# A change to a kernel

A Trainium2 kernel in raw Bass. Each change is traced through the code before it is run; then its result is given, and at the end why.

## The inputs

From the reference program:

~~~python
kernel_name = 'mk_conv_seq_d4_conv_nhwc512_r4_fe2bd6'
~~~

The reference program's inputs, by name, type and shape:

~~~text
x: float32 [8, 16, 16, 128]
L0_conv_Wq: float32 [128, 16]
L0_conv_bq: float32 [16]
L0_conv_Wk: float32 [128, 16]
L0_conv_bk: float32 [16]
L0_conv_Wv: float32 [128, 128]
L0_conv_bv: float32 [128]
L0_conv_gamma: float32 [1]
L1_conv_w1: float32 [2, 8, 16, 16]
L1_conv_b1: float32 [2, 8, 16]
L1_conv_w2: float32 [2, 8, 16, 16]
L1_conv_b2: float32 [2, 8, 16]
L2_conv_Wq: float32 [128, 16]
L2_conv_bq: float32 [16]
L2_conv_Wk: float32 [128, 16]
L2_conv_bk: float32 [16]
L2_conv_Wv: float32 [128, 128]
L2_conv_bv: float32 [128]
L2_conv_gamma: float32 [1]
L3_conv_gn_gamma: float32 [128]
L3_conv_gn_beta: float32 [128]
L3_conv_wq: float32 [128, 128]
L3_conv_bq: float32 [128]
L3_conv_wk: float32 [128, 128]
L3_conv_bk: float32 [128]
L3_conv_wv: float32 [128, 128]
L3_conv_bv: float32 [128]
L3_conv_wo: float32 [128, 128]
L3_conv_bo: float32 [128]
~~~

## The kernel

This version passes the check below. Parts that the changes do not touch are left out, as marked.

~~~python
from collections import namedtuple
from contextlib import ExitStack
import numpy as np
import concourse.bass as bass
from concourse import mybir
BATCH, HEIGHT, WIDTH, C = 8, 16, 16, 128
TOKENS = HEIGHT * WIDTH
TILE = 128
TILES = TOKENS // TILE
LAYERS = 4
MIXER, NORMED = 1, 3
CQ = C // 8
CV = C + 1
# ... lines 14 to 24 left out
HALF = (TILE // 2 + FIXED // 2, TILE // 2)
SUMS = sum(HALF)
FREQ = 2 * SUMS
def frequency_orders():
    pairs, backward = [], []
    for rows in ROWS:
        fixed, first, second = [], [], []
        for h in rows:
            for v in range(WIDTH):
# ... lines 34 to 36 left out
                elif partner not in first:
                    first.append((h, v))
                    second.append(partner)
        f = len(fixed) // 2
        a = fixed[:f] + first + fixed[f:]
# ... lines 42 to 45 left out
def shape_constants():
# ... lines 47 to 53 left out
    for rows, (first, second), order in zip(ROWS, pairs, backward_order):
# ... lines 55 to 58 left out
        forward += [(table(first) + table(second)) / 2, (table(first) - table(second)) / 2]
# ... lines 60 to 68 left out
CONSTANT_WIDTHS = [C, FREQ, TILES * TILE, C, C]
Job = namedtuple("Job", "layer image")
JOBS = [Job(layer, image) for layer in range(LAYERS) for image in range(BATCH)]
JOBS.insert(NORMED * BATCH, None)
SLOTS = len(JOBS) + 1
LAST = JOBS[-1]
def job_at(slot, back):
    return JOBS[slot - back] if 0 <= slot - back < len(JOBS) else None
def attends(job):
    return job is not None and job.layer != MIXER
def mixes(job):
    return job is not None and job.layer == MIXER
def scales(job):
    return attends(job) and job.layer > MIXER
def is_plain(job):
    return attends(job) and job.layer != NORMED
def by_age(now, plain, normed):
    if is_plain(job_at(now, plain)):
# ... lines 87 to 92 stand in the diff
    before = job.layer - (job.layer > MIXER)
    return (0 if mixes(job) else before * BATCH) + job.image + 1
PREPARED = {5: ["mixer0", "mixer1"], 7: ["mixer2", "mixer3"], 19: ["weights3", "values3"],
            21: ["bias3"]}
PAIR = 2
def completed_pair(job):
    if job is None or job.layer != NORMED - 1 or job.image % PAIR != PAIR - 1:
        return None
    return job.image // PAIR
HC = C // 2
HC = C // 2
GROUP = 32
GROUPED = C // GROUP
COLUMNS = ["b1k", "b1n", "b2k", "b2n", "gn_gamma", "gn_beta", "bq3", "bv3",
           "gamma0", "gamma2", "bq0", "bk0", "bq2", "bk2"]
def prepared_until(slot):
    return sum(len(names) for now, names in PREPARED.items() if now <= slot)
def build(nc, x_rows_d, x_t_d, ident_columns_d, constants_d, plain_d, values0_d, values_d,
# ... lines 111 to 115 left out
    with ctx:
        def sb(name, shape):
            return ctx.enter_context(nc.sbuf_tensor(name, shape, fp32))
        def sem(name):
            return ctx.enter_context(nc.semaphore(name))
        ident_columns = sb("ident_columns", [C, C + len(COLUMNS)])
        ident = ident_columns[:, 0:C]
        column = {n: ident_columns[:, C + k:C + k + 1] for k, n in enumerate(COLUMNS)}
        constants = sb("constants", [C, sum(CONSTANT_WIDTHS)])
        at, views = 0, {}
        for name, width in zip(CONSTANTS, CONSTANT_WIDTHS):
            views[name] = constants[:, at:at + width]
            at += width
# ... lines 129 to 143 left out
        second = sb("second", [C, 2, HC])
        y_bias = sb("y_bias", [C, 2])
        minus_half = sb("minus_half", [C, 1])
        warm_up = sb("warm_up", [C, TOKENS])
        act_warm = sb("act_warm", [C, 1])
        xt_in = sb("xt_in", [C, BATCH, TOKENS])
        rows = sb("rows", [TILE, BATCH, TILES, C])
        stream = sb("stream", [C, BATCH, TOKENS])
        normed = sb("normed", [C, 4, TOKENS])
        u = sb("u", [C, 2, TILES, TILE])
        qk = sb("qk", [C, 2, 2, PAIR, TILE])
        v = sb("v", [TILE, BATCH, TILES, CV])
        negated = sb("negated", [TILE, 2, TILES, TOKENS])
        lowest = sb("lowest", [TILE, 2, TILES])
        probs = sb("probs", [TILE, 2, TILES, TOKENS])
        total = sb("total", [TILE, 2, TILES])
        inverse = sb("inverse", [TILE, 4, TILES])
        probs_t = sb("probs_t", [TILE, 2, TILES, TOKENS])
# ... lines 162 to 168 stand in the diff
        turned = sb("turned", [C, 2, TOKENS])
        stats = sb("stats", [C, BATCH, 2, 3])
        mean_sum = sb("mean_sum", [C, BATCH])
        group_mean = sb("group_mean", [C, BATCH])
        deviation = sb("deviation", [C, BATCH, 2])
        square = sb("square", [C, BATCH, 2])
        inner = sb("inner", [C, BATCH, 2])
        spreads = sb("spreads", [C, BATCH, 2])
        spread = sb("spread", [C, BATCH])
        group_var = sb("group_var", [C, BATCH])
# ... lines 179 to 182 left out
        banks = ctx.enter_context(nc.psum_tensor("banks", [128, 8, 512], fp32))
        def half(job):
            return job.image % 2
        QUARTER_BANKS = [0, 1, 6, 7]
        def energy_bank(job):
            return banks[:, half(job), :]
        def energy_quarter(job, group):
            at = half(job) * TILE
            return banks[:, QUARTER_BANKS[group], at:at + TILE]
        def energy_pair(job, tile):
            at, column_at = QUARTER_BANKS[2 * tile], half(job) * TILE
            return banks[:, at:at + 2, column_at:column_at + TILE]
        u_bank, z_bank = banks[:, 2, 0:TOKENS], banks[:, 2, 0:FREQ]
# ... lines 196 to 214 stand in the diff
        def last_mixed_bank(tile):
            return banks[:, 0 if tile else 2, 0:TILE]
        ident_loaded = sem("ident_loaded")
        plain_loaded = sem("plain_loaded")
        values0_loaded = sem("values0_loaded")
        values_loaded = sem("values_loaded")
        blocks_loaded = sem("blocks_loaded")
        constants_loaded = sem("constants_loaded")
        layer3_loaded = sem("layer3_loaded")
        xt_loaded = [sem(f"xt_loaded{k}") for k in range(len(XT_LOADS))]
# ... lines 225 to 238 left out
        mixer_ready = sem("mixer_ready")
        pool_constants = sem("pool_constants")
        u_psum, u_ready = sem("u_psum"), sem("u_ready")
        v_psum, v_ready = sem("v_psum"), sem("v_ready")
        energy_psum, negated_ready = sem("energy_psum"), sem("negated_ready")
        probs_ready, inverse_ready = sem("probs_ready"), sem("inverse_ready")
        scaled_ready = sem("scaled_ready")
        probs_t_psum, probs_t_ready = sem("probs_t_psum"), sem("probs_t_ready")
        mixed_psum = sem("mixed_psum")
        layer_done = {n: sem(f"layer_done{n}") for n in range(LAYERS)}
# ... lines 249 to 255 stand in the diff
        stats_ready, mean_sum_ready = sem("stats_ready"), sem("mean_sum_ready")
        group_mean_psum, group_mean_ready = sem("group_mean_psum"), sem("group_mean_ready")
        spread_steps, spread_ready = sem("spread_steps"), sem("spread_ready")
        variance_psum, group_var_ready = sem("variance_psum"), sem("group_var_ready")
        scale_steps, normed_ready = sem("scale_steps"), sem("normed_ready")
        def channels_first(job):
            if job.layer == 0:
                return xt_in[:, job.image, :]
            if job.layer == NORMED:
                return normed[:, job.image % 4, :]
            return stream[:, job.image, :]
        def wait_channels_first(engine, job):
            if job.layer == 0:
                engine.wait_ge(xt_loaded[[e > job.image for _, e in XT_LOADS].index(True)], 16)
            elif job.layer == NORMED:
                engine.wait_ge(normed_ready, job.image + 1)
            else:
                engine.wait_ge(layer_done[MIXER], job.image + 1)
        def strided(t, start, step, length):
            at = t[:, start:start + 1]
            return bass.AP(at.tensor, at.offset, [list(at.ap[0]), [step, 2], [1, length]])
        def flat(t):
            return t.rearrange("p t k -> p (t k)")
        def halves(columns):
            return columns.rearrange("p (a b) -> p a b", a=2)
        block = ctx.enter_context(nc.Block())
        def load_xt(engine, k):
            begin, end = XT_LOADS[k]
            engine.dma_start(flat(xt_in[:, begin:end]),
                             x_t_d[:, begin * TOKENS:end * TOKENS]).then_inc(xt_loaded[k], 16)
        def load_x(engine, k):
            begin, end = X_LOADS[k]
            at = TILES * C
            engine.dma_start(rows[:, begin:end].rearrange("p b t c -> p (b t c)"),
                             x_rows_d[:, begin * at:end * at]).then_inc(x_loaded[k], 16)
        def store(engine, i, at, tokens):
            engine.dma_start(out[:, i, at:at + tokens],
                             stream[:, i, at:at + tokens]).then_inc(stored, 16)
        @block.sync
        def _(sp):
# ... lines 296 to 300 left out
            for i in range(BATCH - 1):
                sp.wait_ge(layer_done[NORMED], i + 1)
                store(sp, i, 0, TOKENS)
# ... lines 304 to 307 left out
        def _(pool):
            def attention_rows():
                pool.wait_ge(ident_loaded, 16)
                for row, name in ((bq3_rows, "bq3"), (bv3_rows, "bv3")):
                    pool.tensor_copy(row[:, :], column[name].to_broadcast([C, C])).then_inc(
                        rows3_ready, 1)
            def mixer_matrices():
                pool.wait_ge(blocks_loaded, 16)
                pool.tensor_tensor(sum_dif[:, 0], blocks[:, 0, 1:3], blocks[:, 1, 1:3],
                                   ALU.add).then_inc(halves_made, 1)
# ... lines 318 to 333 left out
                pool.tensor_tensor(i_plus_b[:, :], diagonal[:, 1, 1], ident,
                                   ALU.add).then_inc(diagonal_ready, 1)
            def scale_probs(job):
                at = job.image % 4
                for tile in range(TILES):
                    pool.wait_ge(inverse_ready, (nth(job) - 1) * TILES + tile + 1)
                    pool.tensor_tensor(probs[:, half(job), tile, :], probs[:, half(job), tile, :],
                                       inverse[:, at, tile:tile + 1].to_broadcast([TILE, TOKENS]),
                                       ALU.mult).then_inc(scaled_ready, 1)
            def channel_spreads(pair):
                this = slice(pair * PAIR, (pair + 1) * PAIR)
# ... lines 345 to 350 left out
                pool.tensor_scalar(inner[:, this], stats[:, this, :, 2], 2.0 / TOKENS, None,
# ... lines 352 to 356 left out
                pool.tensor_tensor(spreads[:, this], square[:, this], inner[:, this],
                                   ALU.add).then_inc(spread_steps, 1)
                pool.wait_ge(spread_steps, steps + 4)
                pool.tensor_tensor(spread[:, this], spreads[:, this, 0], spreads[:, this, 1],
                                   ALU.add).then_inc(spread_ready, 1)
            def norm_scales(pair):
                this = slice(pair * PAIR, (pair + 1) * PAIR)
# ... lines 364 to 369 left out
                pool.tensor_tensor(gn_scale[:, this], rstd[:, this],
                                   column["gn_gamma"].to_broadcast([C, PAIR]),
                                   ALU.mult).then_inc(scale_steps, 1)
                pool.wait_ge(scale_steps, steps + 2)
                pool.tensor_tensor(gn_product[:, this], gn_scale[:, this], group_mean[:, this],
                                   ALU.mult).then_inc(scale_steps, 1)
                pool.wait_ge(scale_steps, steps + 3)
                pool.tensor_tensor(gn_shift[:, this],
                                   column["gn_beta"].to_broadcast([C, PAIR]),
                                   gn_product[:, this], ALU.subtract).then_inc(scale_steps, 1)
# ... lines 380 to 393 stand in the diff
                if i >= 4:
                    pool.wait_ge(energy_psum, nth(job) - 4)
                pool.tensor_scalar(normed[:, i % 4, :], stream[:, i, :], gn_scale[:, i:i + 1],
                                   gn_shift[:, i:i + 1], ALU.mult, ALU.add).then_inc(
                                       normed_ready, 1)
            def slot(now):
                this, ahead, weighed = job_at(now, 0), job_at(now, -1), by_age(now, 2, 1)
                scale_pair = completed_pair(job_at(now, 6))
                spread_pair = completed_pair(job_at(now, 5))
                if ahead is not None and ahead.layer == NORMED:
# ... lines 404 to 410 left out
                if mixes(this):
# ... lines 412 to 419 left out
        def _(pe):
# ... lines 421 to 425 left out
            def prepare(name, k):
# ... lines 427 to 430 left out
                if name == "weights3":
# ... lines 432 to 434 left out
                    mm = small_products(b, layer3[:, 0:C], layer3[:, C:2 * C + 1], column["bq3"],
                                        bq3_rows[:, :])
                elif name == "values3":
                    mm = nc.tensor.matmul(b[:, 0:C], wv_t, wo, start=True, stop=True)
                elif name == "bias3":
                    mm = nc.tensor.matmul(b[:, 0:C], bv3_rows[:, :], wo, start=True, stop=True)
                elif name == "mixer0":
                    pe.wait_ge(diagonal_ready, 7)
                    mm = nc.tensor.matmul(b[:, 0:C], cas, diagonal[:, 0, 0], start=True, stop=True)
                elif name == "mixer1":
                    mm = nc.tensor.matmul(b[:, 0:C], cas, diagonal[:, 1, 0], start=True, stop=True)
                elif name == "mixer2":
                    mm = nc.tensor.matmul(b[:, 0:C], a2_t, i_plus_b[:, :], start=True, stop=True)
                else:
                    nc.tensor.matmul(b[:, 0:C], b2_t, i_plus_b[:, :], start=True, stop=False)
                    nc.tensor.matmul(b[:, 0:C], ident, a2, start=False, stop=True)
                    mm = nc.tensor.matmul(b[:, C:C + 1], i_plus_b[:, :], column["b2k"],
                                          start=True, stop=True)
                mm.then_inc(strip_psum, 1)
# ... lines 454 to 461 left out
            def project_pair(job, now):
                if prepared_until(now):
                    pe.wait_ge(strip_taken, prepared_until(now))
                if job == Job(MIXER + 1, 0):
                    pe.wait_ge(z_ready, BATCH)
                elif job.image > 0:
                    pe.wait_ge(u_ready, nth(job) - 1)
                for i in range(PAIR):
                    wait_channels_first(pe, Job(job.layer, job.image + i))
                    source = channels_first(Job(job.layer, job.image + i))
                    for which in range(2):
                        for group in range(GROUPED):
                            tile = group % TILES if which else group // TILES
                            at = group * GROUP
                            mm = nc.tensor.matmul(
                                qk_bank[at:at + GROUP, which, i],
                                plain[:, job.layer // 2, which],
                                source[:, tile * TILE:(tile + 1) * TILE], start=True, stop=True)
                mm.then_inc(u_psum, PAIR)
            def project_v(job):
# ... lines 482 to 485 left out
                for tile in range(TILES):
                    mm = nc.tensor.matmul(value_bank[:, tile * CV:(tile + 1) * CV],
                                          channels_first(job)[:, tile * TILE:(tile + 1) * TILE],
                                          vw[NORMED][:, :], start=True, stop=True)
                mm.then_inc(v_psum, 1)
            def values_of_pair(job):
                if job.image == 0:
                    pe.wait_ge(weights_ready[job.layer], 2)
                if job == Job(MIXER + 1, 0):
                    pe.wait_ge(first_ready, BATCH)
                elif job.image > 0:
# ... lines 497 to 499 left out
                for i in range(PAIR):
                    source = channels_first(Job(job.layer, job.image + i))
                    for tile in range(TILES):
                        mm = nc.tensor.matmul(plain_value_bank[:, i, tile],
                                              source[:, tile * TILE:(tile + 1) * TILE],
                                              vw[job.layer][:, 0:C], start=True, stop=True)
                mm.then_inc(v_psum, PAIR)
            def energies(job):
                pe.wait_ge(u_ready, nth(job))
                if job.image == 0:
                    pe.wait_ge(negated_ready, (nth(job) - 1) * TILES)
                for tile in range(TILES):
                    mm = nc.tensor.matmul(
                        energy_bank(job)[:, tile * TOKENS:(tile + 1) * TOKENS],
                        u[:, half(job), tile, :], channels_first(job), start=True, stop=True)
                mm.then_inc(energy_psum, 1)
# ... lines 516 to 522 stand in the diff
                at = job.image // PAIR % 2
                for i in range(PAIR):
                    for group in range(GROUPED):
                        own = slice(group * GROUP, group * GROUP + CQ)
                        mm = nc.tensor.matmul(
                            energy_quarter(Job(job.layer, job.image + i), group),
                            qk[own, at, 0, i], qk[own, at, 1, i], start=True, stop=True)
                mm.then_inc(energy_psum, PAIR)
            def transpose_probs(job):
                if job == JOBS[0]:
# ... lines 533 to 537 left out
                for tile in range(TILES):
                    pe.wait_ge(ready, before + tile + 1)
                    for m in range(TILES):
                        at = m * TOKENS + tile * TILE
                        mm = nc.tensor.transpose(
                            probs_t_bank[:, at:at + TILE],
                            probs[:, half(job), tile, m * TILE:(m + 1) * TILE], ident)
                mm.then_inc(probs_t_psum, 1)
            def mix_values(job):
# ... lines 547 to 549 left out
                if i > 0:
                    pe.wait_ge(layer_done[n], i)
                elif n == NORMED:
                    pe.wait_ge(layer_done[n - 1], BATCH)
                elif n == MIXER + 1:
                    pe.wait_ge(layer_done[MIXER], BATCH)
                values_of = v[:, i]
                if n == 0:
                    for tile in range(TILES):
                        for m in range(TILES):
                            mm = nc.tensor.matmul(
                                mixed_bank[:, tile * C:(tile + 1) * C],
                                probs_t[:, half(job), m, tile * TILE:(tile + 1) * TILE],
                                values_of[:, m, 0:C], start=(m == 0), stop=(m == TILES - 1))
                else:
                    for m in range(TILES):
                        mm = nc.tensor.matmul(mixed_bank, values_of[:, m, 0:C],
                                              probs_t[:, half(job), m, :],
                                              start=(m == 0), stop=(m == TILES - 1))
                mm.then_inc(mixed_psum, 1)
            def transpose_last(tile):
# ... lines 571 to 573 left out
                for m in range(TILES):
                    mm = nc.tensor.transpose(
                        last_turned_bank(tile)[:, m],
                        probs[:, half(LAST), tile, m * TILE:(m + 1) * TILE], ident)
                mm.then_inc(last_turned_psum, 1)
            def transpose_next_to_last():
# ... lines 580 to 583 left out
                for tile in range(TILES):
                    for m in range(TILES):
                        at = m * TOKENS + tile * TILE
                        mm = nc.tensor.transpose(
                            next_to_last_turned_bank[:, at:at + TILE],
                            probs[:, half(job), tile, m * TILE:(m + 1) * TILE], ident)
                mm.then_inc(probs_t_psum, 1)
            def mix_next_to_last():
# ... lines 592 to 594 left out
                for m in range(TILES):
                    mm = nc.tensor.matmul(next_to_last_mixed_bank, v[:, job.image, m, 0:C],
                                          probs_t[:, half(job), m, :],
                                          start=(m == 0), stop=(m == TILES - 1))
                mm.then_inc(next_to_last_mixed, 1)
            def mix_last(tile):
# ... lines 601 to 603 left out
                for m in range(TILES):
                    mm = nc.tensor.matmul(
# ... lines 606 to 608 left out
                mm.then_inc(last_mixed, 1)
            def forward_tokens(job):
                i = job.image
                pe.wait_ge(layer_done[0], i + 1)
# ... lines 613 to 616 left out
                sums_and_differences = halves(z_bank)
                at = 0
                for tile in range(TILES):
                    pairs = HALF[tile]
                    mm = nc.tensor.matmul(sums_and_differences[:, :, at:at + pairs],
                                          rows[:, i, tile, :],
                                          halves(views["forward"][:, 2 * at:2 * (at + pairs)]),
                                          start=True, stop=True)
                    at += pairs
                mm.then_inc(z_psum, 1)
            def first_product(job):
                i = job.image
                pe.wait_ge(z_ready, i + 1)
                if i == 0:
                    pe.wait_ge(mixer_ready, 2)
                    pe.wait_ge(v_ready, BATCH)
                else:
                    pe.wait_ge(first_ready, i)
                b = w_bank
                nc.tensor.matmul(b[:, 0:SUMS], mixer[:, 0], z[:, half(job), 0:SUMS],
                                 start=True, stop=True)
                nc.tensor.matmul(b[:, SUMS:FREQ], mixer[:, 1], z[:, half(job), SUMS:FREQ],
                                 start=True, stop=True).then_inc(w_psum, 1)
# ... lines 640 to 646 stand in the diff
                    pe.wait_ge(negated_ready, BATCH * TILES)
                else:
                    pe.wait_ge(y_ready, i - 1)
                skip = FIXED // 2
                for tile, (at, step) in enumerate(((0, SUMS + skip), (HALF[0], SUMS))):
                    for side in range(2):
# ... lines 653 to 684 stand in the diff
                    at = TOKENS + tile * TILE
                    nc.tensor.transpose(result_bank(job)[:, at:at + TILE], rows[:, i, tile, :],
                                        ident)
            def backward_tokens(job):
                i = job.image
                pe.wait_ge(g_ready, i + 1)
                for tile in range(TILES):
                    mm = nc.tensor.matmul(result_bank(job)[:, tile * TILE:(tile + 1) * TILE],
                                          g[:, half(job), tile, :],
                                          views["backward"][:, tile * TILE:(tile + 1) * TILE],
                                          start=True, stop=True)
                mm.then_inc(back_psum, 1)
            def group_means(pair):
# ... lines 698 to 700 left out
                elif pair > 2:
                    pe.wait_ge(group_mean_ready, pair)
                nc.tensor.matmul(mean_bank(pair), views["half_average"],
                                 mean_sum[:, pair * PAIR:(pair + 1) * PAIR],
                                 start=True, stop=True).then_inc(group_mean_psum, 1)
            def group_variances(pair):
                pe.wait_ge(spread_ready, pair + 1)
                if pair == 0:
                    pe.wait_ge(u_ready, 2 * BATCH)
                else:
                    pe.wait_ge(negated_ready, 2 * BATCH * TILES)
                    pe.wait_ge(group_var_ready, pair)
                nc.tensor.matmul(variance_bank(pair), views["half_average"],
# ... lines 714 to 721 stand in the diff
                    forward_tokens(this)
                if attends(back1) and not is_plain(back1) and back1 != LAST:
                    energies(back1)
                if plain_pair(this):
                    project_pair(this, now)
                if attends(this) and not is_plain(this):
                    project_u(this)
                if plain_pair(back1):
                    values_of_pair(back1)
                if mean_pair is not None:
                    group_means(mean_pair)
                if variance_pair is not None:
                    group_variances(variance_pair)
                if now in PREPARED:
# ... lines 736 to 748 stand in the diff
                if attends(this) and not is_plain(this):
# ... lines 750 to 758 stand in the diff
            for _ in range(WARM_UP):
                nc.tensor.matmul(banks[:, 0, 0:TOKENS], warm_up[:, 0:C], warm_up[:, :],
                                 start=True, stop=True)
            pe.wait_ge(plain_loaded, 16)
            for now in range(len(JOBS)):
                slot(now)
            transpose_next_to_last()
            mix_values(JOBS[-3])
            mix_next_to_last()
            for tile in range(TILES):
# ... lines 769 to 772 left out
        def _(act):
            def move_u(job):
                act.wait_ge(u_psum, nth(job))
                nc.scalar.activation(flat(u[:, half(job)]), u_bank, ACT.Identity,
                                     bias=uw[:, C:C + 1]).then_inc(u_ready, 1)
            def move_pair(job):
                act.wait_ge(u_psum, nth(job) + PAIR - 1)
                for which, name in enumerate(("bq", "bk")):
                    move = nc.scalar.activation(
                        qk[:, job.image // PAIR % 2, which], qk_bank[:, which], ACT.Identity,
                        bias=column[f"{name}{job.layer}"])
                move.then_inc(u_ready, PAIR)
            def exponents(job):
                for tile in range(TILES):
                    act.wait_ge(negated_ready, (nth(job) - 1) * TILES + tile + 1)
                    if tile == 0 and nth(job) > 2:
                        act.wait_ge(inverse_ready, (nth(job) - 2) * TILES)
                    nc.scalar.activation(probs[:, half(job), tile, :], negated[:, half(job), tile, :],
                                         ACT.Exp, bias=lowest[:, half(job), tile:tile + 1],
# ... lines 792 to 794 left out
            def move_probs(job):
                act.wait_ge(probs_t_psum, nth(job))
                nc.scalar.activation(flat(probs_t[:, half(job)]), probs_t_bank,
                                     ACT.Copy).then_inc(probs_t_ready, 1)
            def move_z(job):
                act.wait_ge(z_psum, job.image + 1)
                nc.scalar.activation(z[:, half(job)], z_bank, ACT.Copy).then_inc(z_ready, 1)
            def move_of_sums(job):
                act.wait_ge(w_psum, job.image + 1)
                nc.scalar.activation(of_sums[:, half(job)], w_bank[:, 0:SUMS],
                                     ACT.Copy).then_inc(of_sums_ready, 1)
            def shrink_top(job):
                act.wait_ge(y_psum, job.image + 1)
                nc.scalar.activation(y_top[:, half(job)], y_bank(job), ACT.Relu,
# ... lines 809 to 840 stand in the diff
            act.dma_start(values0[:, :], values0_d).then_inc(values0_loaded, 16)
            act.wait_ge(ident_loaded, 16)
            for now in range(SLOTS):
                slot(now)
                if now == 0:
                    load_x(act, 0)
                    act.dma_start(values[:, :], values_d).then_inc(values_loaded, 16)
                    load_x(act, 1)
                if now == 3:
                    act.dma_start(layer3[:, :], layer3_d).then_inc(layer3_loaded, 16)
# ... lines 851 to 858 left out
        def _(dve):
# ... lines 860 to 866 left out
            def gated_values(n):
                loaded = values0 if n == 0 else values
                gamma = column["gamma0" if n == 0 else "gamma2"]
# ... lines 870 to 874 left out
            def take_prepared(name, k, made):
# ... lines 876 to 879 left out
                elif name == "values3":
                    nc.vector.tensor_copy(vw[3][:, 0:C], b[:, 0:C]).then_inc(weights_ready[3], 1)
                elif name == "bias3":
                    dve.wait_ge(values_loaded, 16)
                    nc.vector.tensor_tensor(vb[3][:, 0:C], b[:, 0:C], values[:, 2 * C:3 * C],
                                            ALU.add).then_inc(weights_ready[3], 1)
                else:
# ... lines 887 to 889 left out
                    else:
                        at = (k - 2) * HC
                        nc.vector.tensor_copy(second[at:at + HC, 0], b[0:HC, 0:HC])
                        nc.vector.tensor_copy(second[at:at + HC, 1], b[HC:C, HC:C]).then_inc(
                            mixer_ready, 1)
                if name == "mixer3":
                    for k, sign in ((0, -1.0), (1, 1.0)):
                        nc.vector.tensor_scalar(y_bias[:, k:k + 1], b[:, C:C + 1], column["b2n"],
                                                sign * SHRINK, ALU.add, ALU.add).then_inc(
# ... lines 899 to 904 left out
            def move_v(job):
# ... lines 906 to 908 left out
                nc.vector.tensor_tensor(
                    v[:, job.image], value_bank.rearrange("p (t k) -> p t k", t=TILES),
                    vb[NORMED][:, :].unsqueeze(1).to_broadcast([TILE, TILES, CV]),
                    ALU.add).then_inc(v_ready, 1)
            def move_pair_of_v(job):
# ... lines 914 to 917 left out
                nc.vector.tensor_tensor(
# ... lines 919 to 921 left out
                    ALU.add).then_inc(v_ready, PAIR)
            def negate_energies(job):
# ... lines 924 to 926 left out
                for tile in range(TILES):
                    if is_plain(job):
                        nc.vector.tensor_scalar(
                            negated[:, half(job), tile, :].rearrange("p (t k) -> p t k", t=TILES),
                            energy_pair(job, tile), -1.0, FMAX, ALU.mult, ALU.min,
                            accum_out=lowest[:, half(job), tile:tile + 1]).then_inc(
                                negated_ready, 1)
                        continue
                    nc.vector.tensor_scalar(
                        negated[:, half(job), tile, :],
                        energy_bank(job)[:, tile * TOKENS:(tile + 1) * TOKENS],
                        v[:, job.image, tile, C:CV], FMAX, ALU.subtract, ALU.min,
                        accum_out=lowest[:, half(job), tile:tile + 1]).then_inc(negated_ready, 1)
# ... lines 940 to 944 left out
            def add_residual(job):
                n, i = job
                dve.wait_ge(mixed_psum, nth(job))
                if n == 0:
# ... lines 949 to 951 left out
                    for tile in range(TILES):
                        add = nc.vector.scalar_tensor_tensor(
                            rows[:, i, tile, :], mixed_bank[:, tile * C:(tile + 1) * C],
                            inverse[:, i % 4, tile:tile + 1], rows[:, i, tile, :], ALU.mult,
                            ALU.add)
                else:
                    if n == NORMED:
                        dve.wait_ge(normed_ready, i + 1)
                    add = nc.vector.tensor_tensor(stream[:, i, :], mixed_bank,
                                                  stream[:, i, :], ALU.add)
                add.then_inc(layer_done[n], 1)
            def copy_next_to_last():
                dve.wait_ge(probs_t_psum, nth(LAST) - 1)
                nc.vector.tensor_copy(flat(probs_t[:, half(JOBS[-2])]),
                                      next_to_last_turned_bank).then_inc(next_to_last_copied, 1)
            def add_next_to_last_residual():
                dve.wait_ge(next_to_last_mixed, 1)
                own = stream[:, JOBS[-2].image, :]
                nc.vector.tensor_tensor(own, next_to_last_mixed_bank, own, ALU.add).then_inc(
                    layer_done[NORMED], 1)
# ... lines 972 to 977 left out
            def add_last_residual(tile):
                dve.wait_ge(last_mixed, tile + 1)
                own = stream[:, LAST.image, tile * TILE:(tile + 1) * TILE]
                nc.vector.tensor_tensor(own, last_mixed_bank(tile), own, ALU.add).then_inc(
                    last_done, 1)
            def channel_stats(job):
                i = job.image
                dve.wait_ge(layer_done[NORMED - 1], i + 1)
                nc.vector.bn_stats(stats[:, i].rearrange("p e s -> p (e s)"),
                                   stream[:, i, :]).then_inc(stats_ready, 1)
            def sum_means(pair):
                this = slice(pair * PAIR, (pair + 1) * PAIR)
                dve.wait_ge(stats_ready, (pair + 1) * PAIR)
                nc.vector.tensor_tensor(mean_sum[:, this], stats[:, this, 0, 1],
                                        stats[:, this, 1, 1], ALU.add).then_inc(mean_sum_ready, 1)
            def move_means(pair):
                dve.wait_ge(group_mean_psum, pair + 1)
                nc.vector.tensor_copy(group_mean[:, pair * PAIR:(pair + 1) * PAIR],
                                      mean_bank(pair)).then_inc(group_mean_ready, 1)
            def shifted_variance(pair):
                dve.wait_ge(variance_psum, pair + 1)
                nc.vector.tensor_scalar(group_var[:, pair * PAIR:(pair + 1) * PAIR],
                                        variance_bank(pair), EPS, None,
                                        ALU.add).then_inc(group_var_ready, 1)
            def shrink(job):
                i = job.image
# ... lines 1004 to 1009 stand in the diff
            def partners_results(job):
# ... lines 1011 to 1017 stand in the diff
                nc.vector.tensor_tensor(first[:, half(job), SUMS:FREQ], of_sums[:, half(job)],
                                        of_differences, ALU.subtract).then_inc(first_ready, 1)
# ... lines 1020 to 1030 stand in the diff
                i = job.image
                dve.wait_ge(back_psum, i + 1)
                dve.wait_ge(turned_ready, i + 1)
                nc.vector.tensor_tensor(stream[:, i, :], result_bank(job)[:, 0:TOKENS],
# ... lines 1035 to 1041 stand in the diff
                    negate_energies(weighed)
                if plain_pair(back1):
                    move_pair_of_v(back1)
                if moved_pair is not None:
                    move_means(moved_pair)
                if shifted_pair is not None:
                    shifted_variance(shifted_pair)
                for k, name in enumerate(PREPARED.get(now, [])):
                    take_prepared(name, k, prepared_until(now))
                if weighed is not None:
                    invert_total(weighed, 0)
                if plain_pair(weighed):
# ... lines 1054 to 1060 stand in the diff
                if weighed is not None and not plain_pair(weighed):
                    invert_total(weighed, 1)
                if mixes(this):
                    partners_results(this)
                    activate(this)
                if mixed is not None and mixed.layer == NORMED - 1:
# ... lines 1067 to 1074 stand in the diff
                    negate_energies(this)
                if now == 6:
                    gated_values(2)
            nc.vector.memset(warm_up[:, :], 0.0).then_inc(warm_up_ready, 1)
            dve.wait_ge(ident_loaded, 16)
            gated_values(0)
            for now in range(len(JOBS)):
                slot(now)
            copy_next_to_last()
            for tile in range(TILES):
# ... lines 1085 to 1090 left out
def kernel(**inputs):
# ... lines 1092 to 1097 left out
    def grouped(bias):
        return np.tile(np.pad(bias, (0, GROUP - CQ)), GROUPED)
    def rows(bias):
        return np.broadcast_to(bias[None, :], (C, C))
# ... lines 1102 to 1130 left out
    out = nc.dram_tensor("out", (C, BATCH, TOKENS), mybir.dt.float32,
# ... lines 1132 to 1136 left out
~~~

## The check

Each version is built for the chip and then run in the instruction-level simulator with its race detector on. The run must end, and the outputs must be finite and agree with the reference within bounds. A version can fail by a data race, a semaphore race, a deadlock, NaN or inf, wrong values, a read of memory that it has not written, or a refusal by the build. The simulator fills memory that was never written with NaN and refuses most reads of bytes that still belong to an earlier tile.

## Change 1, to the kernel above

~~~diff
--- before.py
+++ after.py
@@ -87,6 +87,10 @@
         return job_at(now, plain)
     last = job_at(now, normed)
     return last if last is not None and last.layer == NORMED else None
+def shares_g_bank(job):
+    return job.image >= BATCH - 3
+def mixed_pair(job):
+    return mixes(job) and job.image % PAIR == PAIR - 1
 def plain_pair(job):
     return is_plain(job) and job.image % PAIR == 0
 def nth(job):
@@ -162,7 +166,7 @@
         z = sb("z", [C, 2, FREQ])
         of_sums = sb("of_sums", [C, 2, SUMS])
         first = sb("first", [C, 2, FREQ])
-        hidden = sb("hidden", [C, 2, 2, FREQ])
+        hidden = sb("hidden", [C, 4, 2, FREQ])
         y_top = sb("y_top", [C, 2, TOKENS])
         y = sb("y", [C, 2, TOKENS])
         g = sb("g", [TILE, 2, TILES, C])
@@ -196,19 +200,18 @@
         qk_bank = banks[:, 2, :].rearrange("p (w i t) -> p w i t", w=2, i=PAIR)
         value_bank, w_bank = banks[:, 3, 0:TILES * CV], banks[:, 3, 0:FREQ]
         plain_value_bank = banks[:, 3, :].rearrange("p (i t c) -> p i t c", i=PAIR, t=TILES)
-        mixed_bank, probs_t_bank = banks[:, 4, 0:TOKENS], banks[:, 5, :]
+        mixed_bank, g_bank = banks[:, 4, 0:TOKENS], banks[:, 4, 0:TOKENS]
+        probs_t_bank = banks[:, 5, :]
         def prepared_strip(k):
             return banks[:, 2, k * TOKENS:k * TOKENS + C + 3]
         def mean_bank(pair):
             return banks[:, 3 if pair < 2 else 6, 0:PAIR]
         def variance_bank(pair):
             return banks[:, 2 if pair == 0 else 7, 0:PAIR]
-        def g_bank(job):
-            return banks[:, 7 if job.image == 0 else 4, 0:TOKENS]
         def y_bank(job):
             return banks[:, half(job), 0:TOKENS]
         def result_bank(job):
-            return banks[:, 4 if job.image >= BATCH - PAIR else 6 + half(job), :]
+            return banks[:, 4 if shares_g_bank(job) else 6 + half(job), :]
         next_to_last_turned_bank, next_to_last_mixed_bank = banks[:, 6, :], banks[:, 3, 0:TOKENS]
         def last_turned_bank(tile):
             return banks[:, 5 if tile else 7, 0:TOKENS].rearrange("p (m t) -> p m t", m=TILES)
@@ -249,7 +252,7 @@
         z_psum, z_ready = sem("z_psum"), sem("z_ready")
         w_psum, of_sums_ready = sem("w_psum"), sem("of_sums_ready")
         first_ready, act_ready = sem("first_ready"), sem("act_ready")
-        other_act_ready = sem("other_act_ready")
+        other_act_ready, last_act_ready = sem("other_act_ready"), sem("last_act_ready")
         y_psum, y_top_ready, y_ready = sem("y_psum"), sem("y_top_ready"), sem("y_ready")
         g_psum, g_ready = sem("g_psum"), sem("g_ready")
         back_psum, turned_ready = sem("back_psum"), sem("turned_ready")
@@ -380,14 +383,12 @@
             def activate_other(job):
                 i = job.image
                 pool.wait_ge(first_ready, i + 1)
-                if i >= 2:
-                    pool.wait_ge(y_psum, i - 1)
-                for side in range(2):
-                    own = slice(side * HC, (side + 1) * HC)
-                    pool.tensor_scalar(
-                        halves(hidden[HC:C, half(job), side]),
-                        strided(first[own, half(job)], SUMS, -SUMS, SUMS),
-                        column["b1n"][own], 0.0, ALU.add, ALU.max).then_inc(other_act_ready, 1)
+                if i >= 4:
+                    pool.wait_ge(y_psum, i - 3)
+                pool.tensor_scalar(
+                    halves(hidden[HC:C, i % 4, 0]), strided(first[0:HC, half(job)], SUMS, -SUMS,
+                                                            SUMS),
+                    column["b1n"][0:HC], 0.0, ALU.add, ALU.max).then_inc(other_act_ready, 1)
             def normalize(job):
                 i = job.image
                 pool.wait_ge(scale_steps, (i // PAIR + 1) * 4)
@@ -516,7 +517,7 @@
             def energies_of_pair(job):
                 pe.wait_ge(u_ready, nth(job) + PAIR - 1)
                 if job == Job(MIXER + 1, 0):
-                    pe.wait_ge(layer_done[MIXER], BATCH - PAIR)
+                    pe.wait_ge(layer_done[MIXER], BATCH - 3)
                     pe.wait_ge(y_ready, BATCH)
                 elif job.image > 0:
                     pe.wait_ge(negated_ready, (nth(job) - 1) * TILES)
@@ -640,7 +641,8 @@
             def second_product(job):
                 i = job.image
                 pe.wait_ge(act_ready, (i + 1) * 2)
-                pe.wait_ge(other_act_ready, (i + 1) * 2)
+                pe.wait_ge(other_act_ready, i + 1)
+                pe.wait_ge(last_act_ready, i + 1)
                 if i == 0:
                     pe.wait_ge(mixer_ready, 6)
                 if i < 2:
@@ -653,32 +655,29 @@
                         o = y_bank(job)[side * HC:(side + 1) * HC, tile * TILE:(tile + 1) * TILE]
                         mm = nc.tensor.matmul(
                             halves(o), second[:, side],
-                            strided(hidden[:, half(job), side], at, step, TILE // 2),
+                            strided(hidden[:, i % 4, side], at, step, TILE // 2),
                             start=True, stop=True)
                 mm.then_inc(y_psum, 1)
             def backward_channels(job):
                 i = job.image
                 pe.wait_ge(y_ready, i + 1)
                 if i == 0:
-                    pe.wait_ge(negated_ready, BATCH * TILES)
-                elif i == 1:
                     pe.wait_ge(layer_done[0], BATCH)
                 else:
                     pe.wait_ge(g_ready, i)
-                if i == BATCH - 1:
+                if i > BATCH - 3:
                     pe.wait_ge(layer_done[MIXER], i)
                 for tile in range(TILES):
-                    mm = nc.tensor.matmul(g_bank(job)[:, tile * C:(tile + 1) * C],
+                    mm = nc.tensor.matmul(g_bank[:, tile * C:(tile + 1) * C],
                                           y[:, half(job), tile * TILE:(tile + 1) * TILE],
                                           views["cas"], start=True, stop=True)
                 mm.then_inc(g_psum, 1)
             def turn(job):
                 i = job.image
-                if i >= BATCH - PAIR:
+                if shares_g_bank(job):
                     pe.wait_ge(g_ready, i + 1)
-                if i < 2:
+                elif i < 2:
                     pe.wait_ge(negated_ready, BATCH * TILES)
-                    pe.wait_ge(g_ready, 1)
                 else:
                     pe.wait_ge(layer_done[MIXER], i - 1)
                 for tile in range(TILES):
@@ -714,8 +713,11 @@
                                  spread[:, pair * PAIR:(pair + 1) * PAIR],
                                  start=True, stop=True).then_inc(variance_psum, 1)
             def slot(now):
-                this, back1, back2, back3 = (job_at(now, k) for k in range(4))
+                this, back1, back2, back3, back4 = (job_at(now, k) for k in range(5))
                 mean_pair, variance_pair = (completed_pair(job_at(now, k)) for k in (5, 6))
+                if mixed_pair(back2) and not mixes(this):
+                    second_product(back3)
+                    second_product(back2)
                 if plain_pair(back2):
                     energies_of_pair(back2)
                 if mixes(this):
@@ -736,13 +738,14 @@
                     pe.wait_ge(u_ready, nth(this))
                     for k, name in enumerate(PREPARED[now]):
                         prepare(name, k)
-                if mixes(back2) and by_age(now, 4, 3):
-                    second_product(back2)
                 if by_age(now, 4, 3):
                     mix_values(by_age(now, 4, 3))
-                if mixes(back3):
-                    backward_channels(back3)
-                if mixes(back2) and not by_age(now, 4, 3):
+                if mixes(back4):
+                    backward_channels(back4)
+                    if not shares_g_bank(back4):
+                        turn(back4)
+                if mixed_pair(back2) and mixes(this):
+                    second_product(back3)
                     second_product(back2)
                 if mixes(this):
                     first_product(this)
@@ -750,9 +753,10 @@
                     project_v(this)
                 if this == LAST:
                     energies(this)
-                if mixes(back3):
-                    turn(back3)
-                    backward_tokens(back3)
+                if mixes(back4):
+                    if shares_g_bank(back4):
+                        turn(back4)
+                    backward_tokens(back4)
                 if by_age(now, 3, 2):
                     transpose_probs(by_age(now, 3, 2))
             pe.wait_ge(warm_up_ready, 1)
@@ -809,32 +813,46 @@
                                      bias=y_bias[:, 0:1]).then_inc(y_top_ready, 1)
             def move_g(job):
                 act.wait_ge(g_psum, job.image + 1)
-                nc.scalar.activation(flat(g[:, half(job)]), g_bank(job),
+                nc.scalar.activation(flat(g[:, half(job)]), g_bank,
                                      ACT.Copy).then_inc(g_ready, 1)
+            def activate_last(job):
+                i = job.image
+                act.wait_ge(first_ready, i + 1)
+                if i >= 4:
+                    act.wait_ge(y_psum, i - 3)
+                nc.scalar.activation(
+                    halves(hidden[HC:C, i % 4, 1]), strided(first[HC:C, half(job)], SUMS, -SUMS,
+                                                            SUMS),
+                    ACT.Relu, bias=column["b1n"][HC:C]).then_inc(last_act_ready, 1)
             def move_turned(job):
                 act.wait_ge(back_psum, job.image + 1)
+                if job.image >= 2:
+                    act.wait_ge(layer_done[MIXER], job.image - 1)
                 nc.scalar.activation(turned[:, half(job)], result_bank(job)[:, TOKENS:2 * TOKENS],
                                      ACT.Copy).then_inc(turned_ready, 1)
             def slot(now):
-                this, back1, back2, back3 = (job_at(now, k) for k in range(4))
+                this, _, back2, back3, back4 = (job_at(now, k) for k in range(5))
                 if by_age(now, 4, 3):
                     move_probs(by_age(now, 4, 3))
                 if mixes(this):
                     move_z(this)
-                if mixes(back3):
-                    move_g(back3)
+                if mixes(back4):
+                    move_g(back4)
                 if attends(this) and not is_plain(this):
                     move_u(this)
                 if by_age(now, 2, 1):
                     exponents(by_age(now, 2, 1))
                 if plain_pair(this):
                     move_pair(this)
-                if mixes(back2):
+                if mixed_pair(back2):
+                    shrink_top(back3)
                     shrink_top(back2)
                 if mixes(this):
                     move_of_sums(this)
-                if mixes(back3):
-                    move_turned(back3)
+                if mixes(back4):
+                    move_turned(back4)
+                if mixes(this):
+                    activate_last(this)
             act.dma_start(ident_columns[:, :], ident_columns_d).then_inc(ident_loaded, 16)
             act.wait_ge(warm_up_ready, 1)
             nc.scalar.activation(act_warm[:, :], warm_up[:, 0:1], ACT.Exp)
@@ -1004,6 +1022,8 @@
                 dve.wait_ge(y_top_ready, i + 1)
                 if i == 0:
                     dve.wait_ge(mixer_ready, 6)
+                if i >= 2:
+                    dve.wait_ge(g_psum, i - 1)
                 nc.vector.scalar_tensor_tensor(
                     y[:, half(job)], y_bank(job), y_bias[:, 1:2], y_top[:, half(job)], ALU.add,
                     ALU.min).then_inc(y_ready, 1)
@@ -1011,7 +1031,8 @@
                 i = job.image
                 dve.wait_ge(of_sums_ready, i + 1)
                 if i >= 2:
-                    dve.wait_ge(other_act_ready, (i - 1) * 2)
+                    dve.wait_ge(other_act_ready, i - 1)
+                    dve.wait_ge(last_act_ready, i - 1)
                 of_differences = w_bank[:, SUMS:FREQ]
                 nc.vector.tensor_tensor(first[:, half(job), 0:SUMS], of_sums[:, half(job)],
                                         of_differences, ALU.add)
@@ -1020,11 +1041,11 @@
             def activate(job):
                 i = job.image
                 dve.wait_ge(first_ready, i + 1)
-                if i >= 2:
-                    dve.wait_ge(y_psum, i - 1)
+                if i >= 4:
+                    dve.wait_ge(y_psum, i - 3)
                 for side in range(2):
                     own = slice(side * HC, (side + 1) * HC)
-                    nc.vector.tensor_scalar(hidden[0:HC, half(job), side], first[own, half(job)],
+                    nc.vector.tensor_scalar(hidden[0:HC, i % 4, side], first[own, half(job)],
                                             column["b1k"][own], 0.0, ALU.add, ALU.max).then_inc(
                                                 act_ready, 1)
             def add_turned(job):
@@ -1035,7 +1056,7 @@
                                         turned[:, half(job)],
                                         ALU.add).then_inc(layer_done[MIXER], 1)
             def slot(now):
-                this, back1, back2, back3 = (job_at(now, k) for k in range(4))
+                this, back1, back2, back3, back4 = (job_at(now, k) for k in range(5))
                 moved_pair, shifted_pair = (completed_pair(job_at(now, k)) for k in (5, 6))
                 weighed, mixed = by_age(now, 2, 1), by_age(now, 4, 3)
                 if plain_pair(back2) or scales(weighed) and not is_plain(weighed):
@@ -1054,7 +1075,8 @@
                     invert_total(weighed, 1)
                 if mixed is not None:
                     add_residual(mixed)
-                if mixes(back2):
+                if mixed_pair(back2):
+                    shrink(back3)
                     shrink(back2)
                 if attends(this) and not is_plain(this):
                     move_v(this)
@@ -1067,8 +1089,8 @@
                     channel_stats(mixed)
                 if completed_pair(mixed) is not None:
                     sum_means(completed_pair(mixed))
-                if mixes(back3):
-                    add_turned(back3)
+                if mixes(back4):
+                    add_turned(back4)
                 if plain_pair(back2):
                     negate_energies(back1)
                 if this == LAST:
~~~

### Trace

1. Hunks in order.
 - New predicates `shares_g_bank` (images 5 to 7) and `mixed_pair` (odd mixer images).
 - `hidden` goes from two slots to four.
 - `g_bank` is always bank 4. `result_bank` is bank 4 for images 5, 6, 7, otherwise bank 6 or 7.
 - New semaphore `last_act_ready`.
 - Pool's `activate_other` does side 0 only, with one increment.
 - `energies_of_pair` waits for `BATCH - 3`.
 - `second_product`, `backward_channels` and `turn` get new waits.
 - The PE slot pairs second products and moves the backward work to `back4`.
 - ACT gains `activate_last`, a wait in `move_turned`, and a new slot order.
 - DVE changes waits in `shrink`, `partners_results`, `activate`, and its slot order.

2. Schedule. Layer 0 holds slots 0 to 7, mixer images 0 to 7 hold slots 8 to 15, layer 2 holds 16 to 23, and None is 24. Image i meets `back4` at slot 12+i. `mixed_pair(back2)` is true at slots 11, 13, 15 and 17, giving second products (0,1), (2,3), (4,5), (6,7). At 17 `this` is layer 2, so the pair is issued first on PE; at 13 and 15 it follows `backward_channels`. Each pair is issued exactly once, since the two conditions differ by `mixes(this)`.

3. `hidden[:, i % 4]`. Can image 4 overwrite image 0 too soon? DVE, Pool and ACT each wait for `y_psum >= i - 3`, which is 1 for i=4 and is met only by `second_product(0)` at slot 11. Image 7 at slot 15 needs 4, from slot 13. DVE writes partitions 0:64 on both sides, Pool 64:128 side 0, ACT 64:128 side 1. PE waits `act_ready` 2(i+1), `other_act_ready` i+1 and `last_act_ready` i+1, so all four pieces are written first. The growth is 4*FREQ floats per partition, about 4 KiB, beside visible tensors far below the limit.

4. New ACT operand. `strided(first[HC:C, half(job)], SUMS, -SUMS, SUMS)` is [64, 2, SUMS], running from SUMS back to 0, inside FREQ = 2*SUMS. The output `halves(...)` has the same shape. Input, output and bias all start at partition 64. Relu(x + bias) equals the removed add-then-max with 0, and the Trainium skill's page on ScalarE says cheap functions such as relu are in every table set. `column["b1n"]` is loaded before the slot loop by `act.wait_ge(ident_loaded, 16)`.

5. `first[:, half]`. `partners_results(i)` overwrites image i-2. Its readers are Pool and ACT; the waits `other_act_ready >= i - 1` and `last_act_ready >= i - 1` count exactly images 0 to i-2. With one Pool increment per job these counts are right. DVE's own reader is `activate(i-2)`; `partners_results(i-1)` comes after it on DVE, `first_product(i)` waits for that one's `first_ready` increment, and through `w_psum` and `of_sums_ready` this comes back to `partners_results(i)` as a wait. Does this wait cycle? ACT does `activate_last(i-2)` two slots earlier, after `move_of_sums` and needing only `first_ready`. No cycle.

6. `y` and `y_top`. `shrink(i)` writes `y[:, half]`, last read by `backward_channels(i-2)`; `g_psum >= i - 1` covers it. `shrink(3)` at slot 13 needs g_psum 2, from `backward_channels(1)`, which PE issues in slot 13 before the second products. `shrink(5)` needs 4, from slot 15, likewise earlier. `shrink(7)` at slot 17 needs 6, from `backward_channels(5)`; PE reaches it after `values_of_pair`, which wants `first_ready` 8 from slot 15 and stream images 0 and 1, done by slot 13. No cycle shows. `y_top` is rewritten after `y_psum` i+1, and PE issued that after `y_ready >= i - 1`, so the old reader is finished.

7. Banks 0 and 1 for `y_bank`. Images 0 and 1 wait `negated_ready` 16; DVE reaches it at the end of slot 8. Image 2 waits `y_ready` 1 and image 3 waits 2, both from slot 11. `y_ready` follows `y_top_ready`, so both the ACT and DVE readers of the bank are done.

8. Bank 4 early. `backward_channels(0)` waits `layer_done[0] >= 8`; the last layer 0 residual is at DVE slot 11, so `mixed_bank` is free. Images 1 to 5 wait `g_ready >= i`, so `move_g(i-1)` has read the bank. The removed `negated_ready` wait guarded g in bank 7, which g no longer uses.

9. Bank 4 late. Image 5 writes g at slot 17 after g_ready 5. `turn(5)` and `backward_tokens(5)` follow g_ready 6: `turn` waits it itself, so PE does not write while ACT reads. Image 6 adds `layer_done[MIXER] >= 6`, meaning `add_turned(5)` is complete, itself after `turned_ready` 6, so both readers have left the bank. Image 7 waits 7. Layer 2's first `mix_values`, at slot 20, waits `layer_done[MIXER]` 8. All closed.

10. Banks 6 and 7. Images 0 to 4 put results there. `turn(0)` and `turn(1)` wait `negated_ready` 16; dropping `g_ready, 1` is right with g gone from bank 7. `turn(2)` to `turn(4)` wait `layer_done[MIXER] >= i - 1`, so image i-2 has been added. Layer 2 energies at slot 18 wait `layer_done[MIXER] >= 5`, exactly images 0 to 4, and `y_ready` 8 for banks 0 and 1. The removed BATCH - PAIR matched the old bank choice.

11. `turned[:, half]`. With image 5 going to bank 4, `turn` no longer waits for image i-2 by itself; the new `layer_done[MIXER] >= i - 1` in `move_turned` supplies that. `g[:, half]` is rewritten after `g_psum` i+1, which PE reaches after `backward_tokens(i-2)`. The Trainium skill's TensorE page says matmuls start and complete in program order, so those reads are done.

12. Deadlock around slots 16 to 19. Slot 16: `project_pair` needs z_ready 8 and images 0 and 1, done; `move_g(4)` comes before `move_pair` on ACT, and PE does not wait `move_pair` before `backward_channels(4)`, whose y_ready 5 came at slot 15. Slot 18: energies need y_ready 8 from DVE slot 17; `project_pair` needs u_ready 10 and images 2 and 3; `backward_channels(6)` needs `add_turned(5)` from DVE slot 17. Then ACT runs `move_g(6)`, `exponents` and `move_pair`. Slot 19: `prepare` needs u_ready 12 from ACT slot 18; `backward_channels(7)` needs `add_turned(6)`, DVE slot 18. `add_turned(7)` ends slot 19, so slot 20's mix proceeds. Slots 11 and 12 go in the same order: PE issues mix, second, first product at 11 and backward, first product at 12, and ACT and DVE consume in that order.

13. Layer 2 inputs now come a slot later: slot 20 needs images 4 and 5, and image 5 ends at slot 17; slot 22 needs 7, ending at 19. These waits are in `wait_channels_first`.

14. Names. ACT's slot drops `back1` and uses it nowhere in its printed body; PE and DVE keep it. `g_bank` is used uncalled in `backward_channels` and `move_g`. `mixed_pair(None)` is false through `mixes`. The Pool slot body that calls `activate_other` is left out, and its signature is unchanged.

15. Weighing. No fault was found. The riskiest access is g in bank 4 for images 6 and 7 over the previous image's result, closed by `pe.wait_ge(layer_done[MIXER], i)` under `if i > BATCH - 3`; next is the reuse of `turned`, closed by the new wait in `move_turned`. The forecast is a pass, with residual doubt from the left-out lines.

Verdict before the run: it passes the check (chance of passing: 88 in 100).

### Result

The version passed the check. It also gave the right result on a Trainium2 chip.

## Why change 1 passed

A near version failed with a data race:

~~~text
RaceCondition: Single-core race (core 0)
WRITE(turned) without proper synchronization with prior op READ(turned) which is DVE instruction #107, but this WRITE is only synchronized with DVE instructions through #106.
Prior Instruction I-1727 : DVE TensorTensor wait:S[turned_ready]>=4 out=[dt.float32@stream_set+768:[[2048, 128], [1, 256]]] in=[dt.float32@banks_set+3584:[[4096, 128], [1, 256]], dt.float32@turned_set+256:[[512, 128], [1, 256]]] op=AluOpType.add  update:S[layer_done1]++1
[cut]
~~~

From that version to this one:

~~~diff
--- before.py
+++ after.py
@@ -827,4 +827,6 @@
             def move_turned(job):
                 act.wait_ge(back_psum, job.image + 1)
+                if job.image >= 2:
+                    act.wait_ge(layer_done[MIXER], job.image - 1)
                 nc.scalar.activation(turned[:, half(job)], result_bank(job)[:, TOKENS:2 * TOKENS],
                                      ACT.Copy).then_inc(turned_ready, 1)
~~~

The weak place is `turned[:, half(job)]` at image 5. `result_bank` now sends image 5 to bank 4 through `shares_g_bank`, and `turn(5)` takes the branch that waits only for `g_ready`. The former `turn` reached `pe.wait_ge(layer_done[MIXER], i - 1)` for every image from 2 on. PE, and ACT after `back_psum`, thereby followed the add of image i-2.

The near version's message fits this. The DVE read waits `turned_ready` 4 and writes stream offset 768 (3 × 256), so it is `add_turned` of image 3. It reads `turned` at 256 (half 1) and bank 7 (3584 / 512). The overwriting instruction is not named; by the half, it is likely `move_turned` of image 5. The order through DVE #106 likely comes from `act_ready` 16, which `second_product(7)` awaits in slot 17: in the printed slot 15, `activate(7)` stands just before `add_turned(3)`.

In this version `act.wait_ge(layer_done[MIXER], job.image - 1)` waits for 4, which is `add_turned(3)`. Images 2 to 4 still get that wait in `turn`. Images 6 and 7 get 6 and 7 in `backward_channels`. The rule, from the message, is that a write must be ordered after the earlier read.

The trace in hindsight. The forecast was right. Step 11 decided it: it says that with image 5 in bank 4 `turn` no longer waits for image i-2, and that the wait in `move_turned` supplies it. The near version's message bears that out. Step 9 correctly closes bank 4 for images 6 and 7, where `backward_channels` waits 6 and 7. One remark in step 5 is false: `activate_last(i-2)` does not need only `first_ready`, since from image 4 on it also waits `y_psum >= i - 3` of its own image, as step 3 says. For images 4 and 5 that wait is met by the second products of slot 11, so the step's finding of no cycle stands. The pass settles, for the simulator, the deadlock walk of step 12. Step 3's growth of about 4 KiB rested on a constant left out, and step 14 on Pool's left-out slot body; the pass shows that `hidden` fits and that the Pool body works with the change, but not the figure itself.

To carry over. When a change moves some images to another PSUM bank and so drops a bank wait in the producer, check for each moved image whether that wait also guarded a later engine's reuse of a two-slot SBUF buffer.
